# A change to a kernel

A Trainium2 kernel in raw Bass. Each change is traced through the code before it is run; then its result is given, and at the end why.

## The inputs

The reference program's inputs, by name, type and shape:

~~~text
x: float32 [4, 64, 128, 128]
L0_conv_w_qkv: float32 [128, 64]
L0_conv_gamma1: float32 [128]
L0_conv_beta1: float32 [128]
L0_conv_pos_relative: float32 [16, 255]
L0_conv_gate_qr: float32 [1]
L0_conv_gate_kr: float32 [1]
L0_conv_gate_v_pos: float32 [1]
L0_conv_gate_v: float32 [1]
L0_conv_gamma_att: float32 [24]
L0_conv_beta_att: float32 [24]
L0_conv_gamma_v: float32 [16]
L0_conv_beta_v: float32 [16]
L1_conv_weight: float32 [64, 64, 3, 3]
L1_conv_pg_weight: float32 [27, 64, 3, 3]
L1_conv_pg_bias: float32 [27]
L2_conv_weight_loc: float32 [64, 64, 3, 3]
L2_conv_weight_L: float32 [64, 64, 9, 9]
L2_conv_bias_loc: float32 [64]
L2_conv_bias_ro: float32 [64]
L2_conv_eps_w: float32 [64, 64, 9]
L2_conv_eps_b: float32 [64]
L3_conv_W1: float32 [64, 64]
L3_conv_b1: float32 [64]
L3_conv_W2: float32 [576, 64]
L3_conv_b2: float32 [576]
L3_conv_alpha: float32 []
~~~

## The kernel

This version passes the check below. Parts that the changes do not touch are left out, as marked.

~~~python
import concourse.bass as bass
from concourse import mybir
from contextlib import ExitStack
import numpy as np
F32 = mybir.dt.float32
BF16 = mybir.dt.bfloat16
I32 = mybir.dt.int32
ALU = mybir.AluOpType
ACT = mybir.ActivationFunctionType
AX = mybir.AxisListType
B, C, H, W = 4, 64, 128, 128
HW = H * W
HALF = H // 2
HEADS, QK, VD = 8, 4, 8
O2 = 128
KK = 9
STEPS = 5
NSEQ = 8
# ... lines 19 to 23 left out
V_GV, V_BV, V_PGB, V_BLOC, V_BRO, V_EPSB, V_B1, V_B2, V_ALPHA, V_W, V_EPS, NVEC = 12, 14, 16, 17, 18, 19, 20, 21, 30, 31, 32, 33
class Steps:
    def __init__(self, eng, sem, start=0):
        self.eng, self.sem, self.start, self.n = eng, sem, start, 0
    def add(self, ins):
        ins.then_inc(self.sem, 1)
        self.n += 1
# ... lines 31 to 35 left out
class Env:
    def __init__(self, nc, ctx):
        self.nc, self.ctx, self.count, self.of_layer = nc, ctx, 0, []
    def sem(self, name):
        self.count += 1
        self.of_layer.append(self.nc.alloc_semaphore(f"{name}_{self.count}"))
        return self.of_layer[-1]
# ... lines 43 to 49 left out
    def sb(self, name, shape, dt=F32):
        return self.ctx.enter_context(self.nc.sbuf_tensor(name, shape, dt))
def load_constants(env, const_dram):
    nc = env.nc
    loaded = env.loaded = env.ctx.enter_context(nc.semaphore("const_loaded"))
    env.loads = 16 * len(const_dram)
# ... lines 56 to 63 left out
    here, stated, link = env.sem("half_loaded0"), env.sem("half_stated"), env.sem("stats_chain")
# ... lines 65 to 90 left out
def group_norm(env, layer):
    nc = env.nc
    moments, summed, var_ready, rooted, link = (env.sem(n) for n in ("gn_moments", "gn_summed", "gn_var", "gn_root", "gn_chain"))
    with (
        nc.sbuf_tensor(f"gn_t{layer}", [128, 4, B], F32) as t,
        nc.psum_tensor(f"gn_p{layer}", [128, 2 * B], F32) as ps,
# ... lines 97 to 123 left out
def qkv_stats(env, x):
    nc = env.nc
    N = 2048
# ... lines 127 to 129 left out
    normed, projected, rectified, stated, link, rooted = (
        env.sem(n) for n in ("x_normed", "qkv_projected", "qkv_rectified", "qkv_stated", "qkv_chain", "qkv_root"))
    kept = env.sem("stats_kept")
    with (
# ... lines 134 to 138 left out
        nc.psum_tensor("qs_p", [128, 2, N], F32) as ps,
# ... lines 140 to 200 left out
def attention_stats(env, x, posrev, v_dram):
# ... lines 202 to 206 left out
        env.sem(n) for n in ("pos_loaded", "pos_grams", "pos_kept", "bc_made", "bc_kept", "ones_set"))
    staged, projected, evacuated, affine, grammed, used, v_scaled, v_stored, link, plink = (
        env.sem(n) for n in ("group_staged", "group_projected", "group_evacuated", "qk_affine", "grammed", "grams_used",
                             "v_affine", "v_stored", "grams_chain", "v_chain"))
    v_ready = env.sem("v_evacuated")
    v_stored1 = env.sem("v_stored1")
    with ExitStack() as m:
# ... lines 214 to 225 left out
        py = m.enter_context(nc.psum_tensor("as_py", [128, 2, 512], F32))
        pg = m.enter_context(nc.psum_tensor("as_pg", [128, 2, 512], F32))
        pb = m.enter_context(nc.psum_tensor("as_pb", [128, 2, 512], F32))
# ... lines 229 to 271 left out
        def _(act):
            act.wait_ge(ones_set, 4)
            with act.Fori(0, B) as b:
                if True:
                    with act.Fori(0, PER) as i:
                        for s in range(2):
                            u = (b * PER + i) * 2 + s
                            act.wait_ge(grammed, (b * PER + i) * 4)
                            for k in range(2):
                                act.wait_ge(projected, (b * PER + i) * 4 + 2 * s + k + 1)
                                src = py[:, k, :].rearrange("p (n f) -> p n f", n=4)
                                dst = yt[:, s, k, :, :].rearrange("p n (q f) -> p n q f", q=2)[:, :, :, 0:32]
# ... lines 284 to 291 left out
        def _(pe):
# ... lines 293 to 297 left out
            for r in range(8):
# ... lines 299 to 303 left out
                for a in range(8):
                    for j in range(4):
# ... lines 306 to 309 left out
                        last = nc.tensor.matmul(pb[32 * j:32 * j + 32, r % 2, 33 * a + 32:33 * a + 33], w, one[:, :],
                                                start=True, stop=True, tile_position=(0, 32 * j))
                last.then_inc(tables_made, 1)
            with pe.Fori(0, B * PER) as v:
                for s in range(2):
                    for k in range(2):
# ... lines 316 to 319 left out
                        for n in range(4):
                            last = nc.tensor.matmul(py[:, k, 128 * n:128 * n + 128], xw[:, s, k, n, :], env.wqkv[:, :],
                                                    start=True, stop=True)
                        last.then_inc(projected, 1)
                    for k in range(2):
                        pe.wait_ge(affine, v * 4 + 2 * s + k + 1)
                        pe.wait_ge(used, v * 2 + s)
                        for n in range(4):
                            for q in range(2):
                                y = yt[:, s, k, n, 33 * q:33 * q + 33]
                                last = nc.tensor.matmul(pg[32 * n:32 * n + 32, k, 64 * q:64 * q + 33], y[:, 0:32], y,
# ... lines 331 to 391 left out
def attention_scales(env):
    nc = env.nc
    summed, var_ready, rooted, const_ready, const_made, link = (
        env.sem(n) for n in ("mom_summed", "att_var", "att_root", "att_const", "att_const_bc", "att_chain"))
    count = float(B * W * H * H)
    with ExitStack() as m:
        t = m.enter_context(nc.sbuf_tensor("sc_t", [128, 8, 3], F32))
        ps = m.enter_context(nc.psum_tensor("sc_p", [128, 512], F32))
# ... lines 400 to 445 left out
def split_qk(env, x, y1, y2):
    nc = env.nc
    N = 8 * H
    PER = W // 16
    img = [env.sem("image_loaded0"), env.sem("image_loaded1")]
    staged, projected, rectified, scaled, high, rest, middle, low = (
        env.sem(n) for n in ("sp_staged", "sp_projected", "sp_rectified", "sp_scaled", "sp_high", "sp_rest", "sp_middle", "sp_low"))
    stored = [env.sem("parts_stored0"), env.sem("parts_stored1")]
    with ExitStack() as m:
# ... lines 455 to 461 left out
        ps = m.enter_context(nc.psum_tensor("sp_ps", [128, 2, N], F32))
# ... lines 463 to 514 left out
        def _(pe):
            with pe.Fori(0, B * PER) as v:
                for s in range(2):
                    pe.wait_ge(staged, 2 * v + s + 1)
                    pe.wait_ge(rectified, 2 * v)
                    for n in range(2):
                        last = nc.tensor.matmul(ps[:, s, 512 * n:512 * n + 512], env.wqkv[:, :],
# ... lines 522 to 544 left out
def attention(env, posrev, y1, y2, v_dram, av_d, den_d, vp_d):
    nc = env.nc
    N = NSEQ * H
# ... lines 548 to 550 left out
    stored = [env.sem("block_stored0"), env.sem("block_stored1")]
# ... lines 552 to 557 left out
    GROUPS = ((0, 3), (24, 2), (40, 1))
    with ExitStack() as m:
# ... lines 560 to 562 left out
        X = sb("at_x", [128, 2, NH, H])
# ... lines 564 to 577 left out
        rows = lambda y, t0, nt, r0, c: y[t0:t0 + nt, r0:r0 + c * HEADS, :]
        @block.sync
        def _(sp):
# ... lines 581 to 587 left out
            def load(k, s):
                px = bass.ds(k * N, N)
                for g, (r0, nt) in enumerate(GROUPS):
                    sp.dma_start(a[r0:r0 + 8 * nt, s, :, :],
                                 y2[0:nt, :, px].rearrange("t (r h) f -> (t r) h f", h=HEADS)).then_inc(arrived[s], 16)
                    q0 = 64 + r0 // 2
                    sp.dma_start(a[q0:q0 + 4 * nt, s, :, :],
                                 y1[0, 0:nt, :, px].rearrange("t (r h) f -> (t r) h f", h=HEADS)).then_inc(arrived[s], 16)
                    for e in range(nt):
                        sp.dma_start(kb[q0 + 4 * e:q0 + 4 * e + 4, s, :, :],
                                     y1[1, g, :, px].rearrange("(r h) f -> r h f", h=HEADS)).then_inc(arrived[s], 16)
# ... lines 599 to 603 left out
            def store(k, s):
                sp.wait_ge(av_out, 4 * k + 4)
                sp.wait_ge(vp_out, 4 * k + 4)
                for j in range(4):
                    src = o1[32 * j:32 * j + 9, s, :, :]
                    every4 = lambda d: d.rearrange("r (a f) p -> r a f p", f=4)[:, :, j, :]
                    sp.dma_start(every4(av_d[bass.ds(k, 1)].rearrange("o c h n p -> (o c) (h n) p")), src[0:8]
                                 ).then_inc(stored[s], 16)
                    sp.dma_start(every4(den_d[bass.ds(k, 1)].rearrange("o h n p -> o (h n) p")), src[8:9]
                                 ).then_inc(stored[s], 16)
                    sp.dma_start(vp_d[bass.ds(k, 1)].rearrange("o c h n p -> (o c) (h n) p")[:, :, 32 * j:32 * j + 32],
                                 o2[32 * j:32 * j + 8, s, :, :]).then_inc(stored[s], 16)
# ... lines 616 to 644 left out
        def _(pe):
            def qk(k, s, q, ts):
                for t in ts:
# ... lines 648 to 653 left out
                    for e in range(4):
                        nh = 16 * q + 4 * t + e
                        c = slice((nh % NSEQ) * H, (nh % NSEQ) * H + H)
                        last = nc.tensor.matmul(pq[:, t % 2, 128 * e:128 * e + 128], kb[64:88, s, nh // NSEQ, c],
# ... lines 658 to 663 left out
            def transposed(k, s, q, t):
# ... lines 665 to 671 left out
                for e in range(4):
                    nh = 16 * q + 4 * t + e
                    last = nc.tensor.transpose(ptt[:, t % 2, 128 * e:128 * e + 128], X[:, s, nh, :], env.ident[:, :])
# ... lines 675 to 681 left out
            def spread(k, s, q, t):
# ... lines 683 to 688 left out
                for e in range(4):
                    last = nc.tensor.matmul(ptt[:, t % 2, 128 * e:128 * e + 128],
# ... lines 691 to 693 left out
            def times_v(k, s, q, t, prev):
# ... lines 695 to 699 left out
                for j in range(4):
                    nh = 16 * q + 4 * t + j
                    at = ((nh % NSEQ) * HEADS + nh // NSEQ) * 9
                    last = nc.tensor.matmul(pvv[32 * j:32 * j + 9, 0, 128 * t:128 * t + 128], vt[:, s, at:at + 9],
# ... lines 704 to 706 left out
            def times_vpos(k, s, f, prev):
# ... lines 708 to 712 left out
                for i in range(8):
                    for j in range(4):
                        p = 32 * j + 8 * f + i
                        last = nc.tensor.matmul(pvv[32 * j:32 * j + 8, 0, 64 * i:64 * i + 64], pv[:, :, 127 - p],
                                                X[:, s, :, p], start=True, stop=True, tile_position=(0, 32 * j))
                last.then_inc(vp_done, 1)
            def relative(k, s, r):
# ... lines 720 to 724 left out
                for i in range(8):
                    p = 8 * r + i
                    last = nc.tensor.matmul(prr[:, r % 2, 64 * i:64 * i + 64], rel[:, 127 - p:255 - p],
# ... lines 728 to 876 left out
def normalise_attention(env, av_d, den_d, vp_d, zav_d, zvp_d):
    nc = env.nc
    N = 2 * NSEQ * H
    PER = 4
    loaded = [env.sem("nz_loaded0"), env.sem("nz_loaded1")]
    stored = [env.sem("nz_stored0"), env.sem("nz_stored1")]
    den_in, turned, den_out = env.sem("sums_loaded"), env.sem("sums_inverted"), env.sem("sums_stored")
    av_ready, vp_ready, stated, kept, link = (
        env.sem(n) for n in ("nz_av", "nz_vp", "nz_stated", "nz_kept", "nz_chain"))
    summed, var_ready, rooted = env.sem("z_summed"), env.sem("z_var"), env.sem("z_root")
    with ExitStack() as m:
        sb = lambda n, s, d=F32: m.enter_context(nc.sbuf_tensor(n, s, d))
        av, vp, den = sb("nz_av", [128, 2, N]), sb("nz_vp", [128, 2, N]), sb("nz_den", [128, 2, N])
        inv = sb("nz_inv", [128, B, NSEQ * H])
# ... lines 891 to 893 left out
        ps = m.enter_context(nc.psum_tensor("nz_ps", [128, 512], F32))
        block = m.enter_context(nc.Block())
        def load(eng, b, i, s):
            for half in range(2):
                for e in range(2):
                    k = b * 16 + half * 8 + i * 2 + e
                    dst = lambda d: d[64 * half:64 * half + 64, s, e * 1024:e * 1024 + 1024]
                    src = lambda d: d[bass.ds(k, 1)].rearrange("o c h n p -> (o h) c (n p)")
                    eng.dma_start(dst(av), src(av_d)).then_inc(loaded[s], 16)
                    eng.dma_start(dst(vp), src(vp_d)).then_inc(loaded[s], 16)
                    eng.dma_start(dst(den), den_d[bass.ds(k, 1)].rearrange("o h n p -> (o h) (n p)")
                                  .rearrange("h (c f) -> h c f", c=1).broadcast_to([HEADS, VD, NSEQ * H])).then_inc(loaded[s], 16)
# ... lines 906 to 984 left out
def add_attention(env, x, zav_d, zvp_d, x1):
# ... lines 986 to 988 left out
    stored = [env.sem("aa_stored0"), env.sem("aa_stored1")]
    scaled, mixed, summed, stated, aggregated, kept = (
        env.sem(n) for n in ("aa_scaled", "aa_mixed", "aa_summed", "aa_stated", "aa_aggr", "aa_kept"))
    with ExitStack() as m:
# ... lines 993 to 998 left out
        def _(sp):
            def load(b, s):
                for z, d in ((za, zav_d), (zp, zvp_d)):
                    sp.dma_start(z[:, s, :, :], d.rearrange("b s r w p -> b (s r) w p")[bass.ds(b, 1), :, :, P * s:P * s + P]
                                 .rearrange("o r w p -> (o r) w p")).then_inc(loaded[s], 16)
                for half in range(2):
                    sp.dma_start(xs[64 * half:64 * half + 64, s, :, :],
                                 x[bass.ds(b, 1), :, P * s:P * s + P, 64 * half:64 * half + 64].rearrange("o c h w -> (o c) h w")
                                 ).then_inc(loaded[s], 16)
# ... lines 1008 to 1028 left out
        def _(dve):
            with dve.Fori(0, B) as b:
                for s in range(2):
# ... lines 1032 to 1035 left out
                    dve.wait_ge(stored[s], 32 * b)
# ... lines 1037 to 1050 left out
def load_padded(sp, xp, x, b, sem, read=None):
    img = x[bass.ds(b, 1)].rearrange("o c h w -> (o c) h w")
    sp.dma_start(xp[0:64, 1:H + 1, 1:W + 1], img).then_inc(sem, 16)
    sp.dma_start(xp[64:128, 0:H, 1:W + 1], img).then_inc(sem, 16)
# ... lines 1055 to 1063 left out
    for p0, p1, r0, r1 in ((0, 128, 1, H), (0, 64, H, H + 1), (64, 128, 0, 1)):
        v = xp[p0:p1, r0:r1, 1:W + 1]
        c.add(nc.vector.tensor_scalar(v, v, env.gsc[p0:p1, bass.ds(b, 1)], env.gsh[p0:p1, bass.ds(b, 1)], ALU.mult, ALU.add))
def convolve(nc, out, weights, xp, row, steps=None):
    for i in range(6):
        ky, kx = i // 3 * 2, i % 3
        last = nc.tensor.matmul(out, weights[:, i, :], xp[:, bass.ds(row + ky, 4), kx:kx + W], start=(i == 0), stop=(i == 5))
    return last
def deformable(env, x1, pgw, dcw, table, x2):
    nc = env.nc
    G = H // 4
    x_in, wl, cleared, link, normed = (env.sem(n) for n in ("xp_loaded", "dcw_loaded", "borders_cleared", "dc_chain", "xp_normed"))
    xt_done, xt_out, t_stored, z_stored = (env.sem(n) for n in ("xt_done", "xt_out", "table_stored", "table_zeroed"))
    conv_done, conv_out, prt_done, mask_out, idx_ready = (
        env.sem(n) for n in ("offsets_done", "offsets_out", "offsets_turned", "mask_out", "indices_ready"))
# ... lines 1079 to 1081 left out
    st_out, o_done, o_out = (env.sem(n) for n in ("samples_out", "group_done", "group_out"))
    raw_in = [env.sem("raw_loaded0"), env.sem("raw_loaded1")]
# ... lines 1084 to 1086 left out
    with ExitStack() as m:
# ... lines 1088 to 1111 left out
        ps = m.enter_context(nc.psum_tensor("dc_ps", [128, 5, 512], F32))
        block = m.enter_context(nc.Block())
        def pairs(eng, b, params, consume, begin=lambda b: None):
# ... lines 1115 to 1126 left out
        def _(sp):
# ... lines 1128 to 1138 left out
            def begin(b):
                if b:
                    sp.wait_ge(conv_done, b * G)
                sp.dma_start(xp[0:64, 1:H + 1, 1:W + 1], x1[b]).then_inc(x_in, 16)
                sp.dma_start(xp[64:128, 0:H, 1:W + 1], x1[b]).then_inc(x_in, 16)
# ... lines 1144 to 1150 left out
            for b in range(B):
                load_raw = lambda g, s: sp.dma_start(
                    raw[:, s, :], x1.rearrange("b c h w -> b c (h w)")[bass.ds(b, 1), :, bass.ds(g * 512, 512)]
                    .rearrange("o c f -> (o c) f")).then_inc(raw_in[s], 16)
                def params(g, s):
                    load_raw(g, s)
                def consume(g, s):
                    sp.wait_ge(o_out, b * G + g + 1)
# ... lines 1159 to 1182 left out
        def _(act):
# ... lines 1184 to 1192 left out
            for b in range(B):
                def params(g, s):
# ... lines 1195 to 1197 left out
                    nc.scalar.activation(off[0:32, :], pc[:, :], ACT.Identity, bias=env.vecs[0:32, V_PGB:V_PGB + 1]).then_inc(conv_out, 1)
# ... lines 1199 to 1209 left out
        def _(pe):
            pe.wait_ge(wl, 32)
            def begin(b):
                pe.wait_ge(normed, b + 1)
# ... lines 1214 to 1224 left out
            for b in range(B):
# ... lines 1226 to 1235 left out
                def consume(g, s):
# ... lines 1237 to 1245 left out
                    pe.wait_ge(o_out, n)
# ... lines 1247 to 1252 left out
        def _(dve):
# ... lines 1254 to 1270 left out
            def begin(b):
# ... lines 1272 to 1275 left out
                nc.vector.tensor_scalar(base[:, :, :, :], base0[:, :, :, :], 1.0, None, ALU.mult).then_inc(normed, 1)
                dve.wait_ge(normed, b + 1)
                assert c.n == PROLOGUE
            begin(0)
            for b in range(B):
# ... lines 1281 to 1308 left out
                def consume(g, s):
# ... lines 1310 to 1328 left out
                    dve.wait_ge(raw_in[s], (n - s) * 8 + 16)
                    dve.wait_ge(out_st[s], (n - s) * 8)
                    nc.vector.tensor_tensor(xo[:, s, :], po[:, :], raw[:, s, :], ALU.add).then_inc(o_out, 1)
                    dve.wait_ge(o_out, n + 1)
# ... lines 1333 to 1347 left out
def bayes_weights(env, ins, wst, bias):
    nc = env.nc
    loaded, e_ready, e_done, l_done, link = (env.sem(n) for n in ("bw_loaded", "bw_abs", "bw_exp", "bw_ln", "bw_chain"))
    with (
# ... lines 1352 to 1354 left out
        nc.sbuf_tensor("bw_low", [128, KK, KK], F32) as low,
# ... lines 1356 to 1359 left out
    ):
        N = C * KK
        @block.sync
        def _(sp):
            for dst, src in ((L[:, :, :, :], ins["l2_L"]), (loc[:, :, :], ins["l2_loc"]), (eps[:, :, :], ins["l2_eps"]),
                             (low[:, :, :], ins["lower"])):
                sp.dma_start(dst, src).then_inc(loaded, 16)
        @block.scalar
        def _(act):
            act.wait_ge(e_ready, 1)
            nc.scalar.activation(e[:, :], e[:, :], ACT.Exp, scale=-1.0).then_inc(e_done, 1)
# ... lines 1371 to 1405 left out
def convolution(env, ins, x2, x3):
# ... lines 1407 to 1409 left out
    normed, link, conv_done, o_out, stated, kept = (
        env.sem(n) for n in ("cv_x_normed", "cv_chain", "cv_done", "cv_out", "x3_stated", "x3_kept"))
    cleared = env.sem("cv_cleared")
    raw_in = [env.sem("cv_raw_loaded0"), env.sem("cv_raw_loaded1")]
    out_st = [env.sem("x3_stored0"), env.sem("x3_stored1")]
    with ExitStack() as m:
# ... lines 1416 to 1426 left out
        def ahead(eng, load, store):
            load(0, 0)
            with eng.Fori(0, G // 2 - 1) as i:
                load(2 * i + 1, 1)
                store(2 * i, 0)
                load(2 * i + 2, 0)
                store(2 * i + 1, 1)
            load(G - 1, 1)
            store(G - 2, 0)
            store(G - 1, 1)
        @block.sync
        def _(sp):
            def load_image(b):
                sp.wait_ge(cleared, 1)
                sp.dma_start(padded[b % 2][0:64, 1:H + 1, 1:W + 1], x2[b]).then_inc(x_in[b % 2], 16)
                sp.dma_start(padded[b % 2][64:128, 0:H, 1:W + 1], x2[b]).then_inc(x_in[b % 2], 16)
            load_image(0)
            for b in range(B):
# ... lines 1445 to 1448 left out
                def load(g, s):
                    sp.dma_start(raw[:, s, :], flat(x2, b, g)).then_inc(raw_in[s], 16)
                def store(g, s):
                    sp.wait_ge(o_out, b * G + g + 1)
                    sp.dma_start(flat(x3, b, g), xo[:, s, :]).then_inc(out_st[s], 16)
                ahead(sp, load, store)
# ... lines 1455 to 1457 left out
        def _(act):
            act.wait_ge(cleared, 1)
            for b in range(B):
                act.wait_ge(x_in[b % 2], 32 * (b // 2) + 32)
                for p0, p1, r0, r1 in ((0, 128, 1, H), (0, 64, H, H + 1), (64, 128, 0, 1)):
                    v = padded[b % 2][p0:p1, r0:r1, 1:W + 1]
                    nc.scalar.activation(v, v, ACT.Identity, scale=env.gsc[p0:p1, b:b + 1], bias=env.gsh[p0:p1, b:b + 1]
                                         ).then_inc(normed, 1)
        @block.tensor
        def _(pe):
            for b in range(B):
                with pe.Fori(0, G // 2) as i:
                    pe.wait_ge(normed, 3 * b + 3)
                    for s in range(2):
                        pe.wait_ge(o_out, b * G + 2 * i)
                        convolve(nc, po[:, s, :], wst, padded[b % 2], 8 * i + 4 * s).then_inc(conv_done, 1)
        @block.vector
        def _(dve):
            c = Steps(dve, link)
# ... lines 1477 to 1480 left out
            with dve.Fori(0, B) as b:
                with dve.Fori(0, G // 2) as i:
                    for s in range(2):
                        n = b * G + 2 * i + s
                        dve.wait_ge(conv_done, n + 1)
                        dve.wait_ge(raw_in[s], (n - s) * 8 + 16)
                        dve.wait_ge(out_st[s], (n - s) * 8)
                        nc.vector.scalar_tensor_tensor(out=xo[:, s, :], in0=po[:, s, :], scalar=bias[0:64, 0:1], in1=raw[:, s, :],
                                                       op0=ALU.add, op1=ALU.add).then_inc(o_out, 1)
                        dve.wait_ge(kept, n)
                        dve.wait_ge(o_out, n + 1)
                        nc.vector.bn_stats(now[:, s, :], xo[:, s, :]).then_inc(stated, 1)
                        dve.wait_ge(stated, n + 1)
                        nc.vector.tensor_scalar(st[:, :, :].rearrange("p b f -> p (b f)")[:, bass.ds(n * 6, 6)], now[:, s, :],
                                                1.0, None, ALU.mult).then_inc(kept, 1)
            dve.wait_ge(kept, B * G)
            full_moments(env, c, st)
def dynamic_filters(env, ins, x3, out):
# ... lines 1499 to 1505 stand in the diff
    ROWS = CH * R
# ... lines 1507 to 1514 stand in the diff
        "products_summed", "squares_summed", "y_joined", "n_joined"))
    rooted, logged, seeded, checked, scaled, refined, moved, stepout, o_out = (env.sem(n) for n in (
        "norm_done", "norm_logged", "inverse_seeded", "seed_checked", "chunk_scaled", "chunk_refined", "rows_moved",
        "last_step_added", "df_out"))
    negated = env.sem("alpha_negated")
    with ExitStack() as m:
        sb = lambda n, s, d=F32: m.enter_context(nc.sbuf_tensor(n, s, d))
        h = sb("df_h", [128, H + 2, PW])
        w1, wp, ws = sb("df_w1", [128, 128]), sb("df_wp", [128, 3, 128]), sb("df_ws", [128, 3, 128])
        pair = sb("df_pair", [128, 64])
        t = sb("df_t", [128, 2, N])
        inv, alpha = sb("df_inv", [128, CH, N]), sb("df_alpha", [128, 1])
        pr, sq = sb("df_pr", [128, RING, N]), sb("df_sq", [128, RING, N])
        yr, nr = sb("df_y", [128, 2, CH, N]), sb("df_n", [128, 2, CH, N])
        ro, yo = sb("df_raw", [128, CH, N]), sb("df_o", [128, CH, N])
        p1 = m.enter_context(nc.psum_tensor("df_p1", [128, N], F32))
        py = m.enter_context(nc.psum_tensor("df_py", [128, N], F32))
        pn = m.enter_context(nc.psum_tensor("df_pn", [128, N], F32))
        pk = m.enter_context(nc.psum_tensor("df_pk", [128, BANKS, N], F32))
        block = m.enter_context(nc.Block())
        rows = lambda n: n.rearrange("p (r w) -> p r w", w=W)
        top = lambda n: GROUPS[n // CH][2] * ROWS + n % CH * R
        centre = lambda n: h[:, top(n) + 1:top(n) + 1 + R:2, 1:W + 1]
        alternate = lambda x, b, g, s: x[b].rearrange("c (r two) w -> c r two w", two=2)[:, g * ROWS // 2:(g + 1) * ROWS // 2, s, :]
        def shifted(n, k):
            y = top(n) + (k % 2 if k < 6 else 2)
            kx = k // 2 if k < 6 else k - 6
# ... lines 1542 to 1557 stand in the diff
                sp.dma_start(h[64:128, y:y + ROWS:2, 1:W + 1], h[0:64, y + 1:y + 1 + ROWS:2, 1:W + 1]).then_inc(copied[g], 16)
            sp.wait_ge(link, 3)
            for g in range(GR):
                load(0, g)
# ... lines 1562 to 1593 stand in the diff
                    pe.wait_ge(normed, b * GR + g + 1)
                nc.tensor.matmul(p1[:, :], w1[:, :], centre(n), start=True, stop=True).then_inc(hidden, 1)
            def tap(n, k):
                j = KK * n + k
                if k == 0:
                    pe.wait_ge(active, n + 1)
                if j >= BANKS:
                    pe.wait_ge(squared, j - BANKS + 1)
                if k < 6:
                    p = slice(64 * (k % 2), 64 * (k % 2) + 64)
                    nc.tensor.matmul(pk[:, j % BANKS, :], wp[p, k // 2, :], t[p, n % 2, :], start=True, stop=True,
                                     tile_position=(64 * (k % 2), 0)).then_inc(tapped, 1)
                else:
                    nc.tensor.matmul(pk[:, j % BANKS, :], ws[:, k - 6, :], t[:, n % 2, :], start=True, stop=True).then_inc(tapped, 1)
            def sums(n):
                pe.wait_ge(product, KK * n + KK)
                if n:
                    pe.wait_ge(yjoined, n)
                for k in range(6):
                    s = k % 2
                    nc.tensor.matmul(py[64 * s:64 * s + 64, :], pair[:, :], pr[:, (KK * n + k) % RING, :], start=(k < 2), stop=False,
                                     tile_position=(0, 64 * s))
                for s in range(2):
# ... lines 1617 to 1627 stand in the diff
            hid(0)
            for n in range(NC):
                for k in range(6):
                    tap(n, k)
                if n:
                    sums(n - 1)
                if n + 1 < NC:
                    hid(n + 1)
                for k in range(6, KK):
                    tap(n, k)
            sums(NC - 1)
        @block.scalar
        def _(act):
            for dst, src in ((w1[:, :], ins["l3_w1"]), (wp[:, :, :], ins["l3_wp"]), (ws[:, :, :], ins["l3_ws"]), (pair[:, :], ins["pair"])):
                act.dma_start(dst, src).then_inc(w_in, 16)
            def norm(b, g):
                act.wait_ge(x_in[g], 32 * (b + 1))
                v = h[:, g * ROWS + 1:(g + 1) * ROWS + 1:2, 1:W + 1]
                nc.scalar.activation(v, v, ACT.Identity, scale=env.gsc[:, b:b + 1], bias=env.gsh[:, b:b + 1]).then_inc(normed, 1)
            def gelu(n):
# ... lines 1648 to 1650 left out
                nc.scalar.activation(t[:, n % 2, :], p1[:, :], ACT.Gelu, bias=env.vecs[:, V_B1:V_B1 + 1]).then_inc(active, 1)
            def square(n, k):
# ... lines 1653 to 1656 left out
                    act.wait_ge(nsummed, n)
                act.wait_ge(product, j + 1)
                bias = V_B2 + (k // 2 if k < 6 else k - 3)
                nc.scalar.activation(sq[:, j % RING, :], pk[:, j % BANKS, :], ACT.Square, bias=env.vecs[:, bias:bias + 1]
                                     ).then_inc(squared, 1)
            def root(q, i):
                act.wait_ge(njoined, CH * q + 2 * i + 2)
                n = nr[:, q % 2, 2 * i:2 * i + 2, :]
                nc.scalar.activation(n, n, ACT.Sqrt).then_inc(rooted, 1)
# ... lines 1666 to 1673 stand in the diff
                act.wait_ge(logged, 2 * q + i + 1)
                n = inv[:, 2 * i:2 * i + 2, :]
                nc.scalar.activation(n, n, ACT.Exp, scale=-1.0).then_inc(seeded, 1)
            act.wait_ge(env.loaded, env.loads)
            for g in range(GR):
                norm(0, g)
            gelu(0)
            for n in range(NC):
                q, c = n // CH, n % CH
                for k in range(KK):
                    square(n, k)
                    if k == 5 and n + 1 < NC:
# ... lines 1686 to 1692 left out
                    if q >= 2 and (c, k) == (3, 2):
                        b, step, g = GROUPS[q - 2]
                        if step == STEPS - 1 and b + 1 < B:
                            norm(b + 1, g)
            for stage in (root, log, seed):
                for i in range(2):
                    stage(Q - 1, i)
        @block.gpsimd
        def _(pool):
# ... lines 1702 to 1738 stand in the diff
            nc.vector.memset(h[0:64, 0:1, 1:W + 1], 0.0).then_inc(link, 1)
            nc.vector.memset(h[64:128, H:H + 1, 1:W + 1], 0.0).then_inc(link, 1)
            dve.wait_ge(link, 3)
            def join(n):
                q, c = n // CH, n % CH
                dve.wait_ge(ysummed, n + 1)
# ... lines 1745 to 1785 stand in the diff
            for n in range(NC):
                q, c = n // CH, n % CH
                b, step, g = GROUPS[q]
                for k in range(KK):
                    j = KK * n + k
                    if k == 0:
                        dve.wait_ge(copied[g], 32 * (b * STEPS + step + 1))
                        if c == 0 and g:
                            dve.wait_ge(copied[g - 1], 32 * (b * STEPS + step + 1))
                    if k == 6 and c == CH - 1 and g + 1 < GR:
                        dve.wait_ge(copied[g + 1], 32 * (b * STEPS + step + 1))
                    dve.wait_ge(tapped, j + 1)
                    bias = V_B2 + (k // 2 if k < 6 else k - 3)
# ... lines 1799 to 1823 stand in the diff
        env.vecs = env.sb("vecs", [128, NVEC])
        env.mv = env.sb("mv", [128, B, 2])
        env.gsc = env.sb("gsc", [128, B])
        env.gsh = env.sb("gsh", [128, B])
        env.gavg = env.sb("gavg", [128, 128])
        env.ident = env.sb("ident", [128, 128])
        env.headsum = env.sb("headsum", [128, 128])
        env.same_head = env.sb("same_head", [128, 33])
        env.wqkv = env.sb("wqkv", [64, O2])
        env.s1 = env.sb("s1", [128, 1])
        env.t1 = env.sb("t1", [128, 1])
        env.tmp = env.sb("tmp", [128, 16])
        env.mom = env.sb("mom", [128, 3, 2])
        env.hconst = env.sb("hconst", [128, HEADS])
        env.alpha = env.sb("alpha", [64, 2])
        env.ab = env.sb("ab", [64, 4])
        env.vavg = env.sb("vavg", [128, 128])
        env.zc = env.sb("zc", [128, 3])
        env.coef = env.sb("coef", [128, 3])
        load_constants(env, [(env.vecs[:, :], ins["vecs"]), (env.gavg[:, :], ins["gavg"]), (env.ident[:, :], ins["ident"]),
# ... lines 1844 to 1849 left out
        v_dram = nc.dram_tensor("v_t", (B, W // 4, H, 4 * HEADS * 9), F32, kind="Internal").ap()
# ... lines 1851 to 1858 left out
        zav_d = nc.dram_tensor("zav_d", (B, 2, 64, W // 2, H), F32, kind="Internal").ap()
        zvp_d = nc.dram_tensor("zvp_d", (B, 2, 64, W // 2, H), F32, kind="Internal").ap()
        x1 = nc.dram_tensor("x1", (B, C, H, W), F32, kind="Internal").ap()
# ... lines 1862 to 1866 left out
        x2 = nc.dram_tensor("x2", (B, C, H, W), F32, kind="Internal").ap()
# ... lines 1868 to 1870 left out
        x3 = nc.dram_tensor("x3", (B, C, H, W), F32, kind="Internal").ap()
        convolution(env, ins, x2, x3)
        group_norm(env, 3)
        dynamic_filters(env, ins, x3, out)
def layout(i):
# ... lines 1876 to 1879 left out
    vecs = np.zeros((128, NVEC), np.float32)
    vecs[:, V_GAMMA1] = f["L0_conv_gamma1"][order]
    vecs[:, V_BETA1] = f["L0_conv_beta1"][order]
    heads = np.arange(128) % 8
    chead = np.arange(128) % 64 // 8
    for j in range(3):
        vecs[:, V_GATT + j] = f["L0_conv_gamma_att"][8 * j + heads]
        vecs[:, V_BATT + j] = f["L0_conv_beta_att"][8 * j + heads]
    for j in range(2):
        vecs[:, V_GV + j] = f["L0_conv_gamma_v"][8 * j + chead]
        vecs[:, V_BV + j] = f["L0_conv_beta_v"][8 * j + chead]
    for v, n in ((V_GATEQ, "gate_qr"), (V_GATEK, "gate_kr"), (V_GATEV, "gate_v"), (V_GATEVP, "gate_v_pos")):
        vecs[:, v] = f["L0_conv_" + n][0]
    taps = np.array([*range(0, 18, 2), *range(1, 18, 2), *range(18, 27)])
    vecs[:27, V_PGB] = f["L1_conv_pg_bias"][taps]
    vecs[:, V_BLOC] = dup(f["L2_conv_bias_loc"])
    vecs[:, V_BRO] = dup(f["L2_conv_bias_ro"])
    vecs[:, V_EPSB] = dup(f["L2_conv_eps_b"])
    vecs[:, V_B1] = dup(f["L3_conv_b1"])
    tap = lambda k: f["L3_conv_b2"][k::9]
    for kx in range(3):
        vecs[:, V_B2 + kx] = np.concatenate([tap(kx), tap(3 + kx)])
        vecs[:, V_B2 + 3 + kx] = dup(tap(6 + kx))
    vecs[:, V_ALPHA] = f["L3_conv_alpha"]
    vecs[:, V_W] = np.arange(128)
# ... lines 1905 to 1955 left out
~~~

## The check

Each version is built for the chip and then run in the instruction-level simulator with its race detector on. The run must end, and the outputs must be finite and agree with the reference within bounds. A version can fail by a data race, a semaphore race, a deadlock, NaN or inf, wrong values, a read of memory that it has not written, or a refusal by the build. The simulator fills memory that was never written with NaN and refuses most reads of bytes that still belong to an earlier tile.

## Change 1, to the kernel above

~~~diff
--- before.py
+++ after.py
@@ -1499,7 +1499,7 @@
     nc = env.nc
     CH, GR, R = 4, 4, 8
     N = R // 2 * W
-    BANKS, RING = 5, 15
+    BANKS, RING, LAG, ADDS = 5, 15, 6, 4
     GROUPS = [(b, step, g) for b in range(B) for step in range(STEPS) for g in range(GR)]
     Q = len(GROUPS)
     NC = Q * CH
@@ -1507,8 +1507,9 @@
     UPDATED = (STEPS - 1) * GR
     x_in = [env.sem(f"df_x_loaded{g}") for g in range(GR)]
     copied = [env.sem(f"df_rows_copied{g}") for g in range(GR)]
-    w_in, normed, link, raw_in, stored = (env.sem(n) for n in (
-        "df_w_loaded", "df_normed", "df_chain", "df_raw_loaded", "df_stored"))
+    w_in, normed, link = (env.sem(n) for n in ("df_w_loaded", "df_normed", "df_chain"))
+    raw_in = [env.sem(f"df_raw_loaded{i}") for i in range(CH)]
+    stored = [env.sem(f"df_stored{i}") for i in range(CH)]
     hidden, active, tapped, product, squared, nadded, sadded = (env.sem(n) for n in (
         "hidden_done", "gelu_done", "tap_done", "product_done", "square_done", "squares_added", "singles_added"))
     ysummed, nsummed, yjoined, njoined = (env.sem(n) for n in (
@@ -1542,16 +1543,28 @@
             return h[:, y:y + R:2, kx:kx + W]
         def updates(b, step, g):
             return b * UPDATED + (step - 1) * GR + g + 1
+        def wait_update(eng, n):
+            b, step, g = GROUPS[n // CH]
+            if step < STEPS - 1:
+                eng.wait_ge(moved, CH * updates(b, step + 1, g) - CH + n % CH + 1)
+            else:
+                eng.wait_ge(stepout, CH * (b * GR + g) + n % CH + 1)
         @block.sync
         def _(sp):
             def load(b, g):
                 for s in range(2):
                     sp.dma_start(h[64 * s:64 * s + 64, g * ROWS + 1:(g + 1) * ROWS + 1:2, 1:W + 1], alternate(x3, b, g, s)
                                  ).then_inc(x_in[g], 16)
-            def load_raw(b, g):
-                for s in range(2):
-                    sp.dma_start(ro[64 * s:64 * s + 64, :, :].rearrange("p c (r w) -> p (c r) w", w=W), alternate(x3, b, g, s)
-                                 ).then_inc(raw_in, 16)
+            def piece(x, o):
+                b, g, i = o // (CH * GR), o // CH % GR, o % CH
+                return [(alternate(x, b, g, s)[:, R // 2 * i:R // 2 * i + R // 2, :], slice(64 * s, 64 * s + 64)) for s in range(2)]
+            def load_raw(o):
+                for src, p in piece(x3, o):
+                    sp.dma_start(rows(ro[p, o % CH, :]), src).then_inc(raw_in[o % CH], 16)
+            def store(o):
+                sp.wait_ge(o_out, o + 1)
+                for dst, p in piece(out, o):
+                    sp.dma_start(dst, rows(yo[p, o % CH, :])).then_inc(stored[o % CH], 16)
             def copy(g):
                 y = g * ROWS
                 sp.dma_start(h[0:64, y + 2:y + 2 + ROWS:2, 1:W + 1], h[64:128, y + 1:y + 1 + ROWS:2, 1:W + 1]).then_inc(copied[g], 16)
@@ -1562,32 +1575,37 @@
             for g in range(GR):
                 sp.wait_ge(normed, g + 1)
                 copy(g)
+            for o in range(CH):
+                load_raw(o)
             for b, step, g in GROUPS:
-                if step == STEPS - 2 and g == 0:
-                    load_raw(b, 0)
                 if step < STEPS - 1:
                     sp.wait_ge(moved, CH * updates(b, step + 1, g))
                     copy(g)
-                else:
+                    continue
+                for i in range(CH):
+                    o = CH * (b * GR + g) + i
+                    store(o)
+                    if o + CH < CH * B * GR:
+                        load_raw(o + CH)
+                    if i == 1 and g and b + 1 < B:
+                        sp.wait_ge(normed, (b + 1) * GR + g)
+                        copy(g - 1)
+                if b + 1 < B:
                     sp.wait_ge(stepout, CH * (b * GR + g + 1))
-                    if b + 1 < B:
-                        load(b + 1, g)
-                    sp.wait_ge(o_out, CH * (b * GR + g + 1))
-                    for s in range(2):
-                        sp.dma_start(alternate(out, b, g, s), yo[64 * s:64 * s + 64, :, :].rearrange("p c (r w) -> p (c r) w", w=W)
-                                     ).then_inc(stored, 16)
-                    if g + 1 < GR:
-                        load_raw(b, g + 1)
-                    if b + 1 < B:
-                        sp.wait_ge(normed, (b + 1) * GR + g + 1)
+                    load(b + 1, g)
+                    if g == GR - 1:
+                        sp.wait_ge(normed, (b + 2) * GR)
                         copy(g)
-            sp.wait_ge(stored, 32 * B * GR)
+            for i in range(CH):
+                sp.wait_ge(stored[i], 32 * B * GR)
         @block.tensor
         def _(pe):
             def hid(n):
                 b, step, g = GROUPS[n // CH]
                 if n:
                     pe.wait_ge(active, n)
+                if n >= LAG + 1:
+                    wait_update(pe, n - LAG - 1)
                 if step:
                     pe.wait_ge(moved, CH * updates(b, step, g))
                 else:
@@ -1617,11 +1635,14 @@
                     last = nc.tensor.matmul(py[64 * s:64 * s + 64, :], env.ident[:, 64 * s:64 * s + 64],
                                             pr[:, (KK * n + 8) % RING, :], start=False, stop=True, tile_position=(0, 64 * s))
                 last.then_inc(ysummed, 1)
-                pe.wait_ge(nadded, 6 * n + 4)
+                pe.wait_ge(squared, KK * n + 6)
                 if n:
                     pe.wait_ge(njoined, n)
-                for s in range(2):
-                    last = nc.tensor.matmul(pn[64 * s:64 * s + 64, :], pair[:, :], sq[:, (KK * n + s) % RING, :], start=True, stop=True,
+                for k in (4, 5, 0, 1):
+                    s = k % 2
+                    if k == 0:
+                        pe.wait_ge(nadded, ADDS * n + 2)
+                    last = nc.tensor.matmul(pn[64 * s:64 * s + 64, :], pair[:, :], sq[:, (KK * n + k) % RING, :], start=(k >= 4), stop=(k < 4),
                                             tile_position=(0, 64 * s))
                 last.then_inc(nsummed, 1)
             pe.wait_ge(w_in, 64)
@@ -1666,8 +1687,8 @@
             def log(q, i):
                 act.wait_ge(rooted, 2 * q + i + 1)
                 if q:
+                    act.wait_ge(checked, CH * (q - 1) + 2 * i + 2)
                     act.wait_ge(scaled, CH * (q - 1) + 2 * i + 2)
-                    act.wait_ge(checked, CH * (q - 1) + 2 * i + 2)
                 nc.scalar.activation(inv[:, 2 * i:2 * i + 2, :], nr[:, q % 2, 2 * i:2 * i + 2, :], ACT.Ln,
                                      bias=env.vecs[:, V_EPS:V_EPS + 1]).then_inc(logged, 1)
             def seed(q, i):
@@ -1702,37 +1723,29 @@
             def add(n, into, other, earlier=0):
                 pool.wait_ge(squared, KK * n + other + 1)
                 if earlier:
-                    pool.wait_ge(nadded, 6 * n + earlier)
+                    pool.wait_ge(nadded, ADDS * n + earlier)
                 a = sq[:, (KK * n + into) % RING, :]
                 nc.gpsimd.tensor_tensor(a, a, sq[:, (KK * n + other) % RING, :], ALU.add).then_inc(nadded, 1)
             def singles(n):
                 pool.wait_ge(product, KK * n + 8)
                 a = pr[:, (KK * n + 6) % RING, :]
                 nc.gpsimd.tensor_tensor(a, a, pr[:, (KK * n + 7) % RING, :], ALU.add).then_inc(sadded, 1)
-            def scale(q, i):
+            def scale(n):
+                q, i = n // CH, n % CH
                 pool.wait_ge(seeded, 2 * q + i // 2 + 1)
-                pool.wait_ge(yjoined, CH * q + i + 1)
+                pool.wait_ge(yjoined, n + 1)
                 y = yr[:, q % 2, i, :]
                 nc.gpsimd.tensor_tensor(y, y, inv[:, i, :], ALU.mult).then_inc(scaled, 1)
             for n in range(NC):
-                q, c = n // CH, n % CH
                 add(n, 0, 2)
                 add(n, 1, 3)
-                if q and c == 2:
-                    scale(q - 1, 1)
-                add(n, 0, 4, 1)
-                add(n, 1, 5, 2)
-                if q and c == 2:
-                    scale(q - 1, 2)
+                if n >= LAG - 1:
+                    scale(n - LAG + 1)
                 singles(n)
                 add(n, 6, 7)
-                if q and c == 2:
-                    scale(q - 1, 3)
-                add(n, 6, 8, 5)
-                if q and c == 1:
-                    scale(q - 1, 0)
-            for i in range(CH):
-                scale(Q - 1, i)
+                add(n, 6, 8, 3)
+            for n in range(NC - LAG + 1, NC):
+                scale(n)
         @block.vector
         def _(dve):
             nc.vector.memset(h[:, :, 0:PW:PW - 1], 0.0).then_inc(link, 1)
@@ -1745,41 +1758,40 @@
                 dve.wait_ge(sadded, n + 1)
                 nc.vector.tensor_tensor(yr[:, q % 2, c, :], py[:, :], pr[:, (KK * n + 6) % RING, :], ALU.add).then_inc(yjoined, 1)
                 dve.wait_ge(nsummed, n + 1)
-                dve.wait_ge(nadded, 6 * n + 6)
+                dve.wait_ge(nadded, ADDS * n + ADDS)
                 nc.vector.tensor_tensor(nr[:, q % 2, c, :], pn[:, :], sq[:, (KK * n + 6) % RING, :], ALU.add).then_inc(njoined, 1)
-            def check(q, i):
-                n = nr[:, q % 2, i, :]
+            def check(n):
+                q, i = n // CH, n % CH
                 dve.wait_ge(seeded, 2 * q + i // 2 + 1)
-                nc.vector.scalar_tensor_tensor(out=n, in0=n, scalar=env.vecs[:, V_EPS:V_EPS + 1], in1=inv[:, i, :],
+                dve.wait_ge(active, min(n + LAG + 1, NC))
+                if n:
+                    wait_update(dve, n - 1)
+                nc.vector.scalar_tensor_tensor(out=p1[:, :], in0=nr[:, q % 2, i, :], scalar=env.vecs[:, V_EPS:V_EPS + 1], in1=inv[:, i, :],
                                                op0=ALU.add, op1=ALU.mult).then_inc(checked, 1)
-            def refine(q, i):
-                y = yr[:, q % 2, i, :]
-                dve.wait_ge(checked, CH * q + i + 1)
-                dve.wait_ge(scaled, CH * q + i + 1)
-                nc.vector.scalar_tensor_tensor(out=y, in0=nr[:, q % 2, i, :], scalar=-2.0, in1=y, op0=ALU.add, op1=ALU.mult
-                                               ).then_inc(refined, 1)
-            def update(q, i):
-                b, step, g = GROUPS[q]
-                n = CH * q + i
+            def refine(n):
+                dve.wait_ge(checked, n + 1)
+                dve.wait_ge(scaled, n + 1)
+                nc.vector.scalar_tensor_tensor(out=p1[:, :], in0=p1[:, :], scalar=-2.0, in1=yr[:, n // CH % 2, n % CH, :],
+                                               op0=ALU.add, op1=ALU.mult).then_inc(refined, 1)
+            def update(n):
+                b, step, g = GROUPS[n // CH]
                 dve.wait_ge(refined, n + 1)
-                y = rows(yr[:, q % 2, i, :])
                 if step < STEPS - 1:
-                    nc.vector.scalar_tensor_tensor(out=centre(n), in0=y, scalar=alpha[:, 0:1], in1=centre(n), op0=ALU.mult, op1=ALU.add
-                                                   ).then_inc(moved, 1)
+                    nc.vector.scalar_tensor_tensor(out=centre(n), in0=rows(p1[:, :]), scalar=alpha[:, 0:1], in1=centre(n),
+                                                   op0=ALU.mult, op1=ALU.add).then_inc(moved, 1)
                 else:
-                    o = CH * (b * GR + g) + i
+                    o = CH * (b * GR + g) + n % CH
                     if o >= CH:
-                        dve.wait_ge(stored, 32 * (o // CH))
-                    nc.vector.scalar_tensor_tensor(out=rows(yo[:, i, :]), in0=y, scalar=alpha[:, 0:1], in1=centre(n), op0=ALU.mult, op1=ALU.add
-                                                   ).then_inc(stepout, 1)
-            def residual(q, i):
-                b, step, g = GROUPS[q]
-                o = CH * (b * GR + g) + i
-                dve.wait_ge(raw_in, 32 * (o // CH + 1))
-                dve.wait_ge(stepout, o + 1)
-                nc.vector.tensor_tensor(yo[:, i, :], yo[:, i, :], ro[:, i, :], ALU.add).then_inc(o_out, 1)
-            CHECK = {(1, 6): 0, (1, 8): 1, (2, 1): 2, (2, 3): 3}
-            REFINE = {(2, 5): 0, (2, 7): 1, (3, 1): 2, (3, 3): 3}
+                        dve.wait_ge(stored[o % CH], 32 * (o // CH))
+                    nc.vector.scalar_tensor_tensor(out=rows(yo[:, o % CH, :]), in0=rows(p1[:, :]), scalar=alpha[:, 0:1], in1=centre(n),
+                                                   op0=ALU.mult, op1=ALU.add).then_inc(stepout, 1)
+            def residual(n):
+                b, step, g = GROUPS[n // CH]
+                if step == STEPS - 1:
+                    o = CH * (b * GR + g) + n % CH
+                    dve.wait_ge(raw_in[o % CH], 32 * (o // CH + 1))
+                    dve.wait_ge(stepout, o + 1)
+                    nc.vector.tensor_tensor(yo[:, o % CH, :], yo[:, o % CH, :], ro[:, o % CH, :], ALU.add).then_inc(o_out, 1)
             dve.wait_ge(env.loaded, env.loads)
             nc.vector.tensor_scalar(alpha[:, :], env.vecs[:, V_ALPHA:V_ALPHA + 1], -1.0, None, ALU.mult).then_inc(negated, 1)
             dve.wait_ge(negated, 1)
@@ -1799,25 +1811,14 @@
                     nc.vector.scalar_tensor_tensor(out=rows(pr[:, j % RING, :]), in0=rows(pk[:, j % BANKS, :]),
                                                    scalar=env.vecs[:, bias:bias + 1], in1=shifted(n, k), op0=ALU.add, op1=ALU.mult
                                                    ).then_inc(product, 1)
-                    if q >= 2 and c == 0 and k < CH:
-                        update(q - 2, k)
-                    if q >= 2 and c == 0 and 4 <= k < 4 + CH and GROUPS[q - 2][1] == STEPS - 1:
-                        residual(q - 2, k - 4)
+                    if n >= LAG and k < 4:
+                        (check, refine, update, residual)[k](n - LAG)
                     if k == 5 and n:
                         join(n - 1)
-                    if q and (c, k) in CHECK:
-                        check(q - 1, CHECK[c, k])
-                    if q and (c, k) in REFINE:
-                        refine(q - 1, REFINE[c, k])
             join(NC - 1)
-            for i in range(CH):
-                check(Q - 1, i)
-                refine(Q - 1, i)
-            for q in (Q - 2, Q - 1):
-                for i in range(CH):
-                    update(q, i)
-                for i in range(CH):
-                    residual(q, i)
+            for n in range(NC - LAG, NC):
+                for stage in (check, refine, update, residual):
+                    stage(n)
 def program(nc, ins, out):
     with ExitStack() as ctx:
         env = Env(nc, ctx)
~~~

### Trace

1. The diff, hunk by hunk.
- Constants: `LAG, ADDS = 6, 4`.
- Semaphores: `raw_in` and `stored` become lists of four.
- Helper `wait_update(eng, n)` waits on `moved` or `stepout`.
- SP: `ro`/`yo` move by chunk (`piece`, `load_raw(o)`, `store(o)`), and the last-step branch reorders `load` and `copy`.
- PE: `hid` gains a wait. `sums` puts four matmuls into `pn` instead of two and waits on `squared` and `nadded`.
- ACT: two waits in `log` swap places.
- Pool: four adds per chunk instead of six, with `scale(n-5)` once per chunk.
- DVE: `check`, `refine` and `update` go through PSUM `p1`, six chunks late, and `residual` goes per chunk.

2. Counts. `CH=4`, `GR=4`, `B=4`, `STEPS=5` give `Q=80`, `NC=320`, `N=512`. `p1`, `py`, `pn` take one bank each and `pk` five, eight in all, unchanged. `wait_update(n)` asks `moved >= 4*updates(b,step+1,g)-4+c+1`. For n=0 this is 4*1-4+0+1=1; for n=17 (step 1, g 0, c 1) it is 4*5-4+2=18. Both equal the number of moves up to n inclusive. On the last step, `4*(b*4+g)+c+1` counts `stepout` the same way.

3. Can `p1` hold two things at once? Chunk m is written by `hid(m)` and read by `gelu(m)`, which increments `active` to m+1. `check(m-6)` waits `active >= (m-6)+7 = m+1`, then writes `p1`. `refine` and `update` follow through `checked` and `refined`. `hid(m+1)` waits `wait_update(pe, m-6)`. First case: `check(0)` in trip 6 waits `active` 7, and `hid(7)` waits for update 0. `hid(1)` to `hid(6)` precede any check. In the tail `min(..., NC)` gives 320 and no later hid exists; `wait_update(dve, n-1)` separates successive checks. Writer and reader never meet in this bank on any pair of engines.

4. Are the operands legal? `check` has SBUF inputs `nr` and `inv` and an fp32 output in PSUM. `refine` reads `p1` and `yr`; `update` reads `rows(p1[:, :])` and `centre(n)`. The Trainium skill (PSUM) allows VectorE 4-byte PSUM writes and at most one PSUM tensor input, and each instruction has at most one. `rows(p1)` is [128,4,128], the shape of `centre(n)`. All start at partition 0, so no quadrant mismatch arises.

5. Are `nr`, `yr` and `inv` alive that long? Chunk n's slots are rewritten by `join(n+8)`, in DVE trip n+9 at k=5. `check(n)` and `refine(n)` run in trip n+6, and `refine` has waited for `scaled`, so Pool is finished too. `log(q,i)` overwrites `inv` only after both `checked` and `scaled` reach `4*(q-1)+2*i+2`. Swapping those two waits leaves the conjunction intact.

6. Does `pn` still hold the sum? Old slot 0 was 0+2+4 and slot 1 was 1+3+5. Now k=4 and 5 start each half, and k=0 and 1 (after `add(n,0,2)`, `add(n,1,3)`) finish it. The halves are different quadrants, so one start does not clear the other's bits. `squared >= 9n+6` covers slots 4 and 5; `nadded >= 4n+2` covers the two adds. `add(n,6,8,3)` waits for the third add, `join` for the fourth. `njoined` guards the old contents.

7. Ring `sq`. With 15 slots, (n,k) for k>=6 reuses (n-1,k-6); for k<6 it reuses (n-2,k+3). Slots 0 and 1 are read by PE and slot 2 by Pool, all before `nsummed` n. Slots 3 to 5 are likewise covered by `nsummed` n-1. Slots 6 to 8 end at `join(n-2)`, and `act.wait_ge(product, j + 1)` for trip n comes after that join in DVE order. The exact condition on `act.wait_ge(nsummed, n)` is left out. A wait on `nsummed` still implies the adds of slots 0 to 3, and now the PE reads of 4 and 5.

8. Ring `pr`: `join(n-1)` at k=5 has waited for `ysummed` and `sadded` before k=6 reuses those slots.

9. Can the engines lock? In a middle trip n, PE issues taps 0..5, `sums(n-1)`, then `hid(n+1)`, which needs update n-6 from DVE k=2. DVE needs only taps 0..2, and `scaled` n-5, which Pool issues in trip n-1. Pool's trip n-1 `scale(n-6)` needs `seeded` and an old join.
The unseen ACT lines place root, log and seed. The old `check(q-1,0)` at (1,6) and `check(q-1,2)` at (2,1) blocked later products, so the passing code must issue the seeds before square (1,7) and square (2,2). New checks for these chunks come at (2,0) and (q+1,0,0), and scales at (1) and (3), after their second add. Pool waiting at c=1 blocks only `join(4q+1)`, which DVE meets in c=2 at k=5.

10. A sharper question: `log(q-1,1)` now needs `check(4q-5)`, which DVE does at (q,1), k=0, and that needs `gelu(4q+1)`, issued by ACT around (q,0), k=5. If the log stood ahead of that gelu, ACT would wait on itself. Its position is left out. `root(q-1,1)` needs `join(4q-1)` at (0,5), and its seed was consumed at (2,1), so a place in c=1 fits, but the printed lines do not fix it.

11. Tail. ACT runs root 0,1, log 0,1, seed 0,1 for q=79. `log(79,1)` waits `checked` 316, i.e. `check(315)`, which uses group 78's seed. DVE's tail starts at n=314, and Pool has `scale(314)` in trip 319 and 315 next. `check(316)` then needs `seeded` 159, which follows. No cycle.

12. Image rows. `update` writes odd rows of its own chunk, which only that chunk's products and `hid` read; other chunks read even rows, made by `copy`. `copy(g)` follows the move of chunk 4q+3 in trip 4q+9, after group q+1's c=0 reads in trip 4q+4. The next step waits `copied` at trip 4q+16.

13. Image change. `load(b+1,g)` waits all four `stepout`. ACT's norm at (q+2,3,2) comes after DVE trip 4q+9, which is c=1 of that group. SP's `copy(g-1)` at i=1 waits `normed >= (b+1)*4+g`, exactly norm(b+1,g-1), issued in the same trip as that store. For g=3 the copy waits `(b+2)*4`; it falls in group 1 of the next image and is first needed at group 2, c=3, k=6.

14. Per-slot DMAs. `load_raw(o+4)` follows `store(o)`, which waited `o_out` o+1, so `ro` has been read. `update` waits `stored[o%4] >= 32*(o//4)`. Each slot has 16 stores, so the final 32*16 agrees. Each semaphore has one pair in flight, as the Trainium skill (DMA) asks.

15. Weighing. No printed line yields a race, wrong sum or illegal operand. The remaining risk is a deadlock if the unseen log precedes gelu. The riskiest access is `check` writing `p1`, closed by `dve.wait_ge(active, min(n + LAG + 1, NC))` with `wait_update(pe, n - LAG - 1)`. The forecast is a pass.

Verdict before the run: it passes the check (chance of passing: 80 in 100).

### Result

The version passed the check. It also gave the right result on a Trainium2 chip.

## Why change 1 passed

A near version failed with a semaphore race:

~~~text
SemaphoreRace: DVE (I-43219) waits for semaphore $141 df_stored_191 >= 32, which can be met by SP (I-14231) (incremented it to 16), SP (I-14232) (incremented it to 32) and also by SP (I-14246) (incremented it to 112), SP (I-14247) (incremented it to 128): on hardware the wait may pass after either.
~~~

From that version to this one:

~~~diff
--- before.py
+++ after.py
@@ -1508,6 +1508,7 @@
     x_in = [env.sem(f"df_x_loaded{g}") for g in range(GR)]
     copied = [env.sem(f"df_rows_copied{g}") for g in range(GR)]
-    w_in, normed, link, raw_in, stored = (env.sem(n) for n in (
-        "df_w_loaded", "df_normed", "df_chain", "df_raw_loaded", "df_stored"))
+    w_in, normed, link = (env.sem(n) for n in ("df_w_loaded", "df_normed", "df_chain"))
+    raw_in = [env.sem(f"df_raw_loaded{i}") for i in range(CH)]
+    stored = [env.sem(f"df_stored{i}") for i in range(CH)]
     hidden, active, tapped, product, squared, nadded, sadded = (env.sem(n) for n in (
         "hidden_done", "gelu_done", "tap_done", "product_done", "square_done", "squares_added", "singles_added"))
@@ -1560,9 +1561,9 @@
             def load_raw(o):
                 for src, p in piece(x3, o):
-                    sp.dma_start(rows(ro[p, o % CH, :]), src).then_inc(raw_in, 16)
+                    sp.dma_start(rows(ro[p, o % CH, :]), src).then_inc(raw_in[o % CH], 16)
             def store(o):
                 sp.wait_ge(o_out, o + 1)
                 for dst, p in piece(out, o):
-                    sp.dma_start(dst, rows(yo[p, o % CH, :])).then_inc(stored, 16)
+                    sp.dma_start(dst, rows(yo[p, o % CH, :])).then_inc(stored[o % CH], 16)
             def copy(g):
                 y = g * ROWS
@@ -1596,5 +1597,6 @@
                         sp.wait_ge(normed, (b + 2) * GR)
                         copy(g)
-            sp.wait_ge(stored, 32 * CH * B * GR)
+            for i in range(CH):
+                sp.wait_ge(stored[i], 32 * B * GR)
         @block.tensor
         def _(pe):
@@ -1781,5 +1783,5 @@
                     o = CH * (b * GR + g) + n % CH
                     if o >= CH:
-                        dve.wait_ge(stored, 32 * (o - CH + 1))
+                        dve.wait_ge(stored[o % CH], 32 * (o // CH))
                     nc.vector.scalar_tensor_tensor(out=rows(yo[:, o % CH, :]), in0=rows(p1[:, :]), scalar=alpha[:, 0:1], in1=centre(n),
                                                    op0=ALU.mult, op1=ALU.add).then_inc(stepout, 1)
@@ -1788,5 +1790,5 @@
                 if step == STEPS - 1:
                     o = CH * (b * GR + g) + n % CH
-                    dve.wait_ge(raw_in, 32 * (o + 1))
+                    dve.wait_ge(raw_in[o % CH], 32 * (o // CH + 1))
                     dve.wait_ge(stepout, o + 1)
                     nc.vector.tensor_tensor(yo[:, o % CH, :], yo[:, o % CH, :], ro[:, o % CH, :], ALU.add).then_inc(o_out, 1)
~~~

The easiest place to break was the change from one store per group to one per chunk. `store(o)` issues two DMAs, and stores of up to four chunks can be in flight before `update` reuses a `yo` slot.

The near version counted them all on one `stored` and waited for `32 * (o - CH + 1)`. That equals 32 only at o=4. The message shows what can meet it: increments to 16 and 32, by issue order those of `store(0)`, but also those to 112 and 128, the seventh and eighth, by issue order those of `store(3)`. The Trainium skill's DMA page gives the rule: DMAs finish independently, and two in flight on one semaphore can fill each other's count.

Now `stored[o % CH]` is awaited at `32 * (o // CH)`. For o=4, `stored[0] >= 32` can be met only by `store(0)`. `store(4)` issues after `sp.wait_ge(o_out, o + 1)`, and `o_out` 5 follows `stepout` 5, whose instruction already passed that wait. So each slot has one pair in flight.

`raw_in[o % CH]` is closed likewise: `load_raw(o + CH)` follows `store(o)`, which needs the `residual` that waited for the earlier load.

The old kernel also used single semaphores, but stored and loaded a whole group as one pair. Each store waited for its own group's `o_out` and each later load for the previous group's, and each of these followed the waits on the pair before.

The trace in hindsight. Step 14 decided it: one pair in flight per slot semaphore. It named the waits but did not write out the chain through `o_out` and `stepout`.

Step 12 is false in "which only that chunk's products and `hid` read": `copy(g)` also reads those odd rows, as in `h[64:128, y + 1:y + 1 + ROWS:2, 1:W + 1]`. The conclusion stands, because a group's next products wait on `copied[g]` before its next update.

Step 10 left open whether `log(q-1,1)` stands ahead of `gelu(4q+1)` on ACT; those lines are left out. The pass shows that no deadlock arises there. Step 7 left a condition on `nsummed` unseen; the simulator met no race there. Step 9 inferred the seeds' places from the old checks. It is too narrow in two uses of "only". Before `update(n-6)` DVE waits not only for the taps and `scaled`: `check(n-6)` also waits on `seeded` and on `active` n+1. Pool waiting at c=1 blocks not only `join(4q+1)`: `scale(4q-4)` also holds back `refine(4q-4)`, which DVE meets earlier, in c=2 at k=1. No cycle follows, because `hid(n)` was issued in the trip before and `check(4q-4)` waits for the same seed at k=0.

To carry over. When one DMA per group is split into one per chunk, check how many increments can be in flight on each semaphore. A wait is safe when it asks for all that has been issued on its semaphore and the next DMA on that semaphore issues after the wait has passed.
